# A change to a kernel

A Trainium2 kernel in raw Bass. Each change is traced through the code before it is run; then its result is given, and at the end why.

## The inputs

The reference program's inputs, by name, type and shape:

~~~text
x: float32 [32, 32, 128]
cond_64: float32 [32, 64]
fside_16xSxS_0: float32 [16, 32, 32]
mask_BxS_bk0: bool [32, 32]
mask_BxS_bf1: bool [32, 32]
L0_cond_wt: float32 [8, 128]
L0_cond_wg: float32 [8, 64]
L0_cond_w_gate: float32 [8, 128, 64]
L0_cond_w_up: float32 [8, 128, 64]
L0_cond_w_down: float32 [8, 64, 128]
L0_cond_sw_gate: float32 [128, 128]
L0_cond_sw_up: float32 [128, 128]
L0_cond_sw_down: float32 [128, 128]
L0_ffn_w_gate: float32 [128, 8]
L0_ffn_b_gate: float32 [8]
L0_ffn_W1: float32 [8, 128, 512]
L0_ffn_b1: float32 [8, 512]
L0_ffn_W2: float32 [8, 512, 128]
L0_ffn_b2: float32 [8, 128]
L1_cond_g_in: float32 [128]
L1_cond_null_attn_bias: float32 [16]
L1_cond_Wq: float32 [128, 1024]
L1_cond_Wkv: float32 [128, 128]
L1_cond_Wo: float32 [1024, 128]
L1_cond_g_out: float32 [128]
L1_ffn_gate_w: float32 [8, 128]
L1_ffn_w1: float32 [512, 8, 128]
L1_ffn_b1: float32 [8, 512]
L1_ffn_w2: float32 [128, 8, 512]
L1_ffn_b2: float32 [8, 128]
L2_cond_g_norm: float32 [128]
L2_cond_Wq: float32 [128, 1024]
L2_cond_Wkv: float32 [128, 128]
L2_cond_q_scale: float32 [64]
L2_cond_k_scale: float32 [64]
L2_cond_null_attn_bias: float32 [16]
L2_cond_w0: float32 [1, 128]
L2_cond_b0: float32 [128]
L2_cond_g0: float32 [128]
L2_cond_w1: float32 [128, 128]
L2_cond_b1: float32 [128]
L2_cond_g1: float32 [128]
L2_cond_w2: float32 [128, 16]
L2_cond_b2: float32 [16]
L2_cond_Wout: float32 [1024, 128]
L2_cond_g_out: float32 [128]
L2_ffn_ln1_w: float32 [128]
L2_ffn_ln1_b: float32 [128]
L2_ffn_ln2_w: float32 [128]
L2_ffn_ln2_b: float32 [128]
L2_ffn_w_qkv: float32 [128, 384]
L2_ffn_b_qkv: float32 [384]
L2_ffn_w_o: float32 [128, 128]
L2_ffn_b_o: float32 [128]
L2_ffn_w_gate: float32 [128, 8]
L2_ffn_w1: float32 [8, 128, 512]
L2_ffn_b1: float32 [8, 512]
L2_ffn_w2: float32 [8, 512, 128]
L2_ffn_b2: float32 [8, 128]
L3_cond_wt: float32 [8, 128]
L3_cond_wg: float32 [8, 64]
L3_cond_w_gate: float32 [8, 128, 64]
L3_cond_w_up: float32 [8, 128, 64]
L3_cond_w_down: float32 [8, 64, 128]
L3_cond_sw_gate: float32 [128, 128]
L3_cond_sw_up: float32 [128, 128]
L3_cond_sw_down: float32 [128, 128]
L3_ffn_router_w: float32 [8, 128]
L3_ffn_gate_w: float32 [8, 128, 256]
L3_ffn_gate_b: float32 [8, 256]
L3_ffn_up_w: float32 [8, 128, 256]
L3_ffn_up_b: float32 [8, 256]
L3_ffn_down_w: float32 [8, 256, 128]
L3_ffn_down_b: float32 [8, 128]
~~~

## The kernel

This version passes the check below. Parts that the changes do not touch are left out, as marked.

~~~python
from contextlib import ExitStack
import numpy as np
import concourse.bass as bass
from concourse import mybir
ALU = mybir.AluOpType
ACT = mybir.ActivationFunctionType
F32 = mybir.dt.float32
F16 = mybir.dt.float16
U8 = mybir.dt.uint8
U32 = mybir.dt.uint32
AX_X = mybir.AxisListType.X
P = 128
BATCH = 32
SEQ = 32
TOK = BATCH * SEQ
TILES = TOK // P
HALF = 512
# ... lines 18 to 20 left out
KEYS = SEQ + 1
LN_EPS = 1e-5
FFN_KINDS = {
    0: dict(gated=False, chunks=4, func=ACT.Relu),
    1: dict(gated=False, chunks=4, func=ACT.Gelu_apprx_tanh),
    2: dict(gated=False, chunks=4, func=ACT.Gelu_apprx_tanh),
    3: dict(gated=True, chunks=2, func=ACT.Silu),
}
ROUTERS = {
    "cond0": dict(keep=2, norm=True, eps=1e-20, scale=0.5),
    "ffn0": dict(keep=1, norm=False, eps=0.0, scale=1.0),
    "ffn1": dict(keep=2, norm=False, eps=0.0, scale=1.0),
    "ffn2": dict(keep=2, norm=True, eps=0.0, scale=1.0),
    "cond3": dict(keep=2, norm=True, eps=1e-20, scale=0.5),
    "ffn3": dict(keep=2, norm=True, eps=1e-9, scale=1.0),
}
STAGES = ["cond0", "ffn0", "res0", "pre1", "att1", "post1", "ffn1", "res1", "pre2", "att2", "post2",
          "ln1", "self2", "ln2", "ffn2", "res2", "cond3", "ffn3", "res3"]
def expert_cols(kind):
    c = kind["chunks"]
    n_up = 2 if kind["gated"] else 1
    weights = n_up * c * P + c * P
    return weights, weights + 1 + n_up * c
COND_CHUNKS = 5
# ... lines 45 to 55 stand in the diff
        ("cond0_wg", 8), ("cond3_wg", 8), ("condT", BATCH), ("ffn0_brow", 8), ("ones_row", P),
        ("pre1_g", 1), ("post1_g", 1), ("pre2_g", 1), ("post2_g", 1), ("ln1_g", 1), ("ln1_b", 1), ("ln2_g", 1),
        ("ln2_b", 1), ("nk1", 1), ("nv1", 1), ("nv2", 1), ("qs2", 1), ("ks2", 1),
        ("bq", 1), ("bk", 1), ("bo", 1), ("relw1", P), ("relw2", 16), ("relb2", 1),
    ]:
# ... lines 61 to 64 left out
ROWS = {}
def _row_layout():
    at = 0
    for name, n in [("relw0", P), ("relb0", P), ("relg0", P), ("relb1", P), ("relg1", P), ("nvrow", 64), ("bv", P)]:
# ... lines 69 to 71 left out
N_ROWS = _row_layout()
N_ATT = TOK + P + 64 + 8 * P
Q_ORDER = [(half, g2, h4) for half in range(2) for g2 in range(2) for h4 in range(4)]
Q_BANKS = (3, 5, 6)
N_SELF = 3 * P + 4 * P
class Chain:
# ... lines 78 to 82 left out
    def wait(self):
        self.eng.wait_ge(self.sem, self.n)
    def step(self, ins):
        self.done(ins)
        self.wait()
# ... lines 88 to 95 left out
def splits_at(kind, k, first=False, last=False):
# ... lines 97 to 104 left out
def interleave(st):
    if FFN_KINDS[int(st[3])]["gated"]:
        return dict(mask=0, weights=0, copy=1, transpose=2, spread=3, pieces=4)
    return dict(mask=0, weights=1, copy=4, transpose=4, spread=6, pieces=2)
# ... lines 109 to 113 left out
def signals_of(st):
    if family(st) == "moe":
# ... lines 116 to 121 left out
        return dict(logits=1, lg_sb=1, ex=1, w16=1, wT=1, wTsb=1, spread=wide, spread_sb=wide, split=1,
                    w_dma0=16 * n, w_dma1=16 * second, w_hi0=2 * n, w_hi1=2 * second, w_split0=2 * n,
                    w_split1=2 * second,
                    gate=steps if cond or gated else 0, up=steps, act=steps, hid=steps, down=steps, wtd=outs, acc=outs,
                    rep=1 if cond else 0, weighed=steps - 2 if cond else 0,
# ... lines 127 to 135 stand in the diff
    def __init__(self, sems, before, out):
        self.sems, self.before = dict(sems, out=out), dict(before, out=0)
    def __getitem__(self, name):
        return self.sems[name]
    def at(self, name, n):
        return self.sems[name], n + self.before[name]
def build_program(nc, dram, out, stages=None):
    stages = STAGES if stages is None else stages
    with ExitStack() as ctx:
# ... lines 145 to 149 left out
        rows = sb("rows", [P, N_ROWS])
# ... lines 151 to 155 left out
        keep_mask = sb("keep_mask", [P, BATCH * KEYS])
# ... lines 157 to 172 left out
        big = sb("big", [P, 8 * TOK])
        q2 = sb("q2", [P, 4 * TOK])
# ... lines 175 to 177 left out
        vself = oT[:, 8 * 512:16 * 512]
        bm = sb("bm", [P, TILES * 16 * KEYS])
# ... lines 180 to 190 left out
        rq = sb("rq", [P, BATCH * 4])
# ... lines 192 to 200 left out
        psum = ctx.enter_context(nc.psum_tensor("psum", [P, 8, HALF], F32))
        def sm(name, lo=0, n=None, p=P):
            at, width = SMALL[name]
            n = width - lo if n is None else n
            return small[0:p, at + lo:at + lo + n]
        def rw(name, p=P):
            at, width = ROWS[name]
            return rows[0:p, at:at + width]
        ident = sm("ident")
# ... lines 210 to 215 left out
        for st in stages:
            stage_out = sem(f"{st}_out")
            if st[:3] == "res":
                S[st] = Signals({}, {}, stage_out)
                continue
            fam = family(st)
            if fam not in shared:
# ... lines 223 to 229 stand in the diff
        rel_s = {n: sem(f"rel_{n}") for n in ("h0", "t0", "t0s", "m1", "h1", "t1", "t1s", "m2", "sb", "sq", "si")}
        use_rel = "att2" in stages
        prev = {}
        before = None
        for st in stages:
# ... lines 235 to 237 left out
        for st in stages:
# ... lines 239 to 256 left out
        at = resid
        for st in stages:
# ... lines 259 to 284 left out
        def _(sp):
# ... lines 286 to 290 left out
            sp.dma_start(rows[:, :], dram["rows"].broadcast_to([P, N_ROWS])).then_inc(c_rows, 16)
# ... lines 292 to 300 left out
            if first_att:
                sp.dma_start(att_w[:, :], dram[f"{first_att}_w"])\
                    .then_inc(c_attw1 if first_att == "att1" else c_attw2, 16)
# ... lines 304 to 333 left out
        def _(pool):
            chain = Chain(pool, pool_chain)
            if "moe" in shared:
                for n in AHEAD_OF:
                    pool.sem_inc(shared["moe"][n], AHEAD)
            def attention_masks(layer):
                s = S[f"att{layer}"]
                if layer == 2 and "att1" in stages:
                    pool.memset(kbd[:, :], 0.0).then_inc(s["zeroed"], 1)
                else:
                    chain.step(pool.memset(vbd[:, :], 0.0))
                    pool.memset(kbd[:, :], 0.0).then_inc(s["zeroed"], 1)
# ... lines 346 to 349 left out
                if layer == 2:
                    pool.wait_ge(c_relr, 64)
                    if "att1" in stages:
                        pool.wait_ge(*S["att1"].at("biased", 2 * TILES))
# ... lines 354 to 357 left out
                keys = mask_f[:, :].rearrange("p (b k) -> p b k", k=KEYS)
                chain.step(pool.memset(mask_f[:, :], 0.0))
                src = mask_u8[:, (layer - 1) * TOK:layer * TOK].rearrange("p (b k) -> p b k", k=SEQ)
                chain.step(pool.tensor_scalar(keys[:, :, 0:SEQ], src, -1.0, -MASKED, ALU.add, ALU.mult))
                chain.step(pool.tensor_tensor(brow[:, layer - 1, :, :], brow[:, layer - 1, :, :],
                                              sm("causal").rearrange("p (g k) -> p g k", k=KEYS), ALU.add))
                for t in range(TILES):
                    for g2 in range(2):
                        b = brow[:, layer - 1, 2 * g2:2 * g2 + 2, :].unsqueeze(1).broadcast_to([P, 4, 2, KEYS])
                        m = keys[:, 4 * t:4 * t + 4, :].unsqueeze(2).broadcast_to([P, 4, 2, KEYS])
                        o = bm[:, (2 * t + g2) * 8 * KEYS:(2 * t + g2 + 1) * 8 * KEYS]
                        pool.tensor_tensor(o.rearrange("p (b q k) -> p b q k", b=4, q=2), b, m, ALU.add)\
# ... lines 370 to 384 stand in the diff
                        s3 = s_sb[:, (t + 1) % 3, :].rearrange("p (a k) -> p a k", k=KEYS)
                        pool.tensor_tensor(s3, s3, red[:, 0, (t + 1) % 2, :].unsqueeze(2).broadcast_to([P, 16, KEYS]),
                                           ALU.subtract).then_inc(s["sub"], 1)
                    if t < 0:
                        continue
                    pool.wait_ge(*s.at("rsum", t + 1))
                    if t >= 2:
                        pool.wait_ge(*s.at("pt", t - 1))
                    for g2 in range(2):
                        o = p_sb[:, t % 2, g2 * 256:(g2 + 1) * 256].rearrange("p (q b k) -> p b q k", q=2, b=4)
                        e = s_sb[:, t % 3, g2 * 8 * KEYS:(g2 + 1) * 8 * KEYS].rearrange("p (b q k) -> p b q k", b=4, q=2)
                        w = red[:, 1, t % 2, 8 * g2:8 * g2 + 8].rearrange("p (b q) -> p b q", b=4).unsqueeze(3)\
                            .broadcast_to([P, 4, 2, SEQ])
                        pool.tensor_tensor(o, e[:, :, :, 0:SEQ], w, ALU.mult).then_inc(s["p"], 1)
            def self_attention(st):
                s = S[st]
                for t in range(TILES):
                    pool.wait_ge(*s.at("rsum", t + 1))
                    if t >= 2:
                        pool.wait_ge(*s.at("pt", t - 1))
# ... lines 405 to 408 left out
                    pool.tensor_tensor(o, e, w, ALU.mult).then_inc(s["p"], 1)
# ... lines 410 to 459 left out
            for st in stages:
# ... lines 461 to 463 left out
                if st == "self2":
                    s = S[st]
                    if "att2" in stages:
                        pool.wait_ge(*S["att2"].at("wo", 2))
                    chain.step(pool.memset(q2[:, :], 0.0))
                    pool.memset(vself, 0.0).then_inc(s["zeroed"], 1)
# ... lines 470 to 475 left out
        def _(pe):
            mm = pe.matmul
# ... lines 478 to 503 left out
            def spread(st, first, n):
# ... lines 505 to 508 left out
                for k in range(first, first + n):
# ... lines 510 to 512 left out
                    mm(psum[:, 6 + k % 2, :], sel16[:, (off + e) * P:(off + e + 1) * P],
                       wT16[:, half * HALF:(half + 1) * HALF], start=True, stop=True).then_inc(s["spread"], 1)
# ... lines 515 to 596 left out
            def layer_norm(st):
# ... lines 598 to 603 left out
                for t in (0, 4, 1, 5, 2, 6, 3, 7):
                    pe.wait_ge(*s.at("norm" if t < 4 else "norm_act", t % 4 + 1))
                    last = pe.transpose(psum[:, 2 + t // 4, (t % 4) * P:(t % 4 + 1) * P], tok[:, t, :], ident)
                    if t % 4 == 3:
                        last.then_inc(s["back"], 1)
            def attention(st):
                s = S[st]
                layer = int(st[3])
                src = SRC[st]
                pe.wait_ge(c_attw1 if layer == 1 else c_attw2, 16)
                Wq, Wk, Wv = att_w[:, 0:TOK], att_w[:, TOK:TOK + P], att_w[:, TOK + P:TOK + P + 64]
                Wo = att_w[:, TOK + P + 64:].rearrange("p (c n) -> p c n", c=8)
                for half in range(2):
                    mm(psum[:, half, :], Wk, src[:, half * HALF:(half + 1) * HALF], start=True, stop=True)\
                        .then_inc(s["k"], 1)
                for t in range(TILES):
                    last = mm(psum[:, 2, t * 64:(t + 1) * 64], src[:, t * P:(t + 1) * P], Wv, start=True, stop=True)
                last.then_inc(s["v"], 1)
                def key_norms():
                    pe.wait_ge(*s.at("sq", 1))
                    for k in range(3):
# ... lines 625 to 641 stand in the diff
                        pe.wait_ge(*s.at("q_sb", k - 2))
                    mm(psum[:, Q_BANKS[k % 3], :], Wq[:, c * P:(c + 1) * P], src[:, half * HALF:(half + 1) * HALF],
# ... lines 644 to 652 stand in the diff
                def scores(t):
                    if t >= 2:
                        pe.wait_ge(*s.at("biased", 2 * t - 2))
                    for g2 in range(2):
                        bank = (0, 1, 2, 5)[2 * (t % 2) + g2]
                        for b in range(4):
                            n = 4 * t + b
                            last = mm(psum[:, bank, b * 66:(b + 1) * 66],
                                      big[:, (g2 * BATCH + n) * P:(g2 * BATCH + n + 1) * P],
                                      kbd[:, n * 66:(n + 1) * 66], start=True, stop=True)
                    last.then_inc(s["sc"], 1)
                def transposes(t):
                    pe.wait_ge(*s.at("p", 2 * t + 2))
                    if t >= 2:
                        pe.wait_ge(*s.at("pt_sb", t - 1))
                    for g in range(4):
                        last = pe.transpose(psum[:, 6 + t % 2, g * P:(g + 1) * P], p_sb[:, t % 2, g * P:(g + 1) * P],
                                            ident)
                    last.then_inc(s["pt"], 1)
                def contexts(t):
                    pe.wait_ge(*s.at("pt_sb", t + 1))
                    if t >= 1:
                        pe.wait_ge(*s.at("o", 4 * t))
                    for bp in range(2):
                        v0 = t * 256 + bp * P
                        mm(psum[:, 3 + bp, :], vbd[:, v0:v0 + P], pT[:, t % 2, :], start=True, stop=True)\
                            .then_inc(s["pv"], 1)
                o = oT[:, :].rearrange("p (n c i) -> p c n i", c=8, i=SEQ)
                def project(half, pairs):
                    for c in pairs:
                        last = mm(psum[:, half, :], Wo[:, c, :], o[:, c, 16 * half:16 * half + 16, :],
                                  start=c == 0, stop=c == 7)
                    if c == 7:
# ... lines 686 to 694 stand in the diff
                    if t < TILES:
                        transposes(t)
                    if t >= 1:
                        contexts(t - 1)
                    if t == 6:
# ... lines 700 to 704 left out
            def self_attention(st):
# ... lines 706 to 708 left out
                for half in range(2):
                    for k in range(2):
                        mm(psum[:, 2 * k + half, :], self_w[:, k * P:(k + 1) * P], src[:, half * HALF:(half + 1) * HALF],
                           start=True, stop=True).then_inc(s["qkv"], 1)
                for t in range(TILES):
                    last = mm(psum[:, 4 + t // 4, (t % 4) * P:(t % 4 + 1) * P], src[:, t * P:(t + 1) * P],
                              self_w[:, 2 * P:3 * P], start=True, stop=True)
                last.then_inc(s["qkv"], 1)
                pe.wait_ge(*s.at("q_sb", 1))
                pe.wait_ge(*s.at("k_sb", 1))
                km = q2[:, :].rearrange("p (g t) -> p g t", g=4)
                def scores(t):
                    if t >= 2:
                        pe.wait_ge(*s.at("sub", t - 1))
                    for b in range(4):
                        n = 4 * t + b
                        last = mm(psum[:, t % 2, b * P:(b + 1) * P], big[:, n * P:(n + 1) * P],
                                  km[:, :, n * SEQ:(n + 1) * SEQ], start=True, stop=True)
                    last.then_inc(s["sc"], 1)
                def transposes(t):
                    pe.wait_ge(*s.at("p", t + 1))
                    if t >= 2:
                        pe.wait_ge(*s.at("pt_sb", t - 1))
                    for g in range(4):
                        last = pe.transpose(psum[:, 2 + t % 2, g * P:(g + 1) * P], p_sb[:, t % 2, g * P:(g + 1) * P],
                                            ident)
                    last.then_inc(s["pt"], 1)
# ... lines 736 to 742 stand in the diff
                        v0 = (t * 4 + g) * P
                        last = mm(psum[:, 4 + t % 2, g * P:(g + 1) * P], pT[:, t % 2, g * P:(g + 1) * P],
                                  vself[:, v0:v0 + P], start=True, stop=True)
                    last.then_inc(s["pv"], 1)
                def context_transpose(t):
# ... lines 748 to 750 left out
                    pe.transpose(psum[:, 6 + t % 2, 0:P], tok[:, t, :], ident).then_inc(s["ct"], 1)
# ... lines 752 to 764 left out
                for b in range(4):
# ... lines 766 to 769 left out
                    last.then_inc(s["wo"], 1)
            def relative_bias():
                pe.wait_ge(rel_s["h0"], 1)
                pe.transpose(psum[:, 0, 0:63], rel[0:63, 0, :], sm("ident", 0, 63, 63)).then_inc(rel_s["t0"], 1)
                pe.wait_ge(rel_s["t0s"], 1)
                mm(psum[0:63, 1, 0:P], rel[:, 1, 0:63], sm("relw1"), start=True, stop=True).then_inc(rel_s["m1"], 1)
                pe.wait_ge(rel_s["h1"], 1)
                pe.transpose(psum[:, 2, 0:63], rel[0:63, 2, :], sm("ident", 0, 63, 63)).then_inc(rel_s["t1"], 1)
# ... lines 778 to 806 left out
        def _(dve):
# ... lines 808 to 811 left out
            def router_top(st):
# ... lines 813 to 817 left out
                chain.wait()
                tt(r8(2), r8(0), r8(1)[:, :, 0:1].broadcast_to([P, 8, 8]), ALU.subtract).then_inc(s["lg_sb"], 1)
            def router_mask(st):
# ... lines 821 to 823 left out
                chain.wait()
                chain.step(dve.tensor_copy(rt[:, 6, :], rt_idx[:, :]))
                iota = sm("iota").unsqueeze(1).broadcast_to([P, 8, 8])
# ... lines 827 to 830 left out
                chain.wait()
            def router_weights(st):
                s, r = S[st], ROUTERS[st]
                ex, m0, em = r8(7), r8(3), r8(5)
                dve.wait_ge(*s.at("ex", 1))
# ... lines 836 to 854 left out
            def ffn(st):
# ... lines 856 to 868 left out
                def product(i, k):
# ... lines 870 to 874 left out
                    stt(h32[:, r, :], psum[:, 2 * (k % 2) + 1, :], ub, gate32[:, k % 2, :],
                        ALU.add, ALU.mult).then_inc(s["prod"], 1)
# ... lines 877 to 881 left out
                def weigh(i, y):
# ... lines 883 to 886 left out
                    stt(wtd[:, half, :], psum[:, 4 + half, :], w_bias[:, slot * 12:slot * 12 + 1], w,
                        ALU.add, ALU.mult).then_inc(s["wtd"], 1)
# ... lines 889 to 926 left out
                dve.sem_inc(s["out"], 1)
            def cond_input(st):
                s = S[st]
                dve.tensor_copy(nxt[0:64, :].rearrange("p (b i) -> p b i", i=SEQ),
                                sm("condT", p=64).unsqueeze(2).broadcast_to([64, BATCH, SEQ])).then_inc(s["rep"], 1)
                split_input(st)
            def cond(st, prepared):
# ... lines 934 to 937 left out
                for k in range(2 * COND_CHUNKS + 2):
                    if k < 2 * COND_CHUNKS:
# ... lines 940 to 946 left out
                        stt(h32[:, r, :], psum[:, 2 * (k % 2) + 1, :], 1.0 / WSCALE, h32[:, r, :],
                            ALU.mult, ALU.mult).then_inc(s["prod"], 1)
# ... lines 949 to 957 left out
            def layer_norm(st):
# ... lines 959 to 963 left out
                chain.wait()
# ... lines 965 to 967 left out
                chain.wait()
                dve.sem_inc(s["stats"], 1)
                dve.wait_ge(*s.at("sq", 1))
                chain.step(dve.reciprocal(rstd[:, :], sq8[:, :]))
                stt(nmr[:, :], mv[:, :, 0], -1.0, rstd[:, :], ALU.mult, ALU.mult).then_inc(s["inv"], 1)
                for t in range(TILES // 2):
                    ts(tok[:, t, :], psum[:, t // 4, (t % 4) * P:(t % 4 + 1) * P], mv[:, t, 0:1], rstd[:, t:t + 1],
                       ALU.subtract, ALU.mult).then_inc(s["norm"], 1)
# ... lines 976 to 979 left out
            def attention(st):
                s = S[st]
                layer = int(st[3])
                kv = kbd[:, :].rearrange("p (b q k) -> p b q k", q=2, k=KEYS)
                nk = sm("nk1")
                dve.wait_ge(*s.at("zeroed", 1))
                dve.wait_ge(*s.at("k", 2))
                if layer == 1:
# ... lines 988 to 994 left out
                    chain.wait()
                    dve.sem_inc(s["kk"], 1)
                else:
# ... lines 998 to 1002 left out
                    chain.step(dve.tensor_copy(k33[:, :, SEQ], nk.broadcast_to([P, BATCH])))
                    tt(oT[:, 2 * TOK:2 * TOK + BATCH * KEYS], flat, flat, ALU.mult).then_inc(s["sq"], 1)
                    dve.wait_ge(*s.at("k_sb", 1))
                    nrm = oT[:, 4 * TOK:4 * TOK + BATCH * KEYS]
                    chain.step(ts(nrm, nrm, 1e-12, None, ALU.max))
                    chain.step(dve.reciprocal(nrm, nrm))
                    chain.step(tt(flat, flat, nrm, ALU.mult))
                    chain.step(ts(flat, flat, sm("qs2"), sm("ks2"), ALU.mult, ALU.mult))
# ... lines 1011 to 1013 left out
                    chain.wait()
                    dve.sem_inc(s["kk"], 1)
                dve.wait_ge(*s.at("v", 1))
                vb = vbd[:, :].rearrange("p (t b d) -> p t b d", b=4, d=64)
                for b in range(4):
                    r = slice(32 * b, 32 * b + 32)
                    chain.done(tt(vb[r, :, b, :], psum[r, 2, :].rearrange("p (t d) -> p t d", d=64),
                                  rw("nvrow")[r, :].unsqueeze(1).broadcast_to([32, TILES, 64]), ALU.subtract))
# ... lines 1022 to 1027 stand in the diff
                    chain.step(ts(r, r, 1e-12, None, ALU.max))
                    chain.step(dve.reciprocal(r, r))
                    chain.step(ts(r, r, 8.0, None, ALU.mult))
                dve.wait_ge(*s.at("bm", 2 * TILES))
                for t in range(-1, TILES):
                    if t + 1 < TILES:
                        n = t + 1
                        if layer == 2 and n % 4 == 0:
                            query_scales(n // 4)
                        dve.wait_ge(*s.at("sc", n + 1))
                        if n >= 3:
                            dve.wait_ge(*s.at("p", 2 * (n - 3) + 2))
                        for g2 in range(2):
                            sl = s_sb[:, n % 3, g2 * 8 * KEYS:(g2 + 1) * 8 * KEYS]
                            table = bm[:, (2 * n + g2) * 8 * KEYS:(2 * n + g2 + 1) * 8 * KEYS]
                            src = psum[:, (0, 1, 2, 5)[2 * (n % 2) + g2], 0:8 * KEYS]
                            if layer == 2:
                                w = rqv[:, g2, 4 * n:4 * n + 4, :].rearrange("p b q -> p (b q)").unsqueeze(2)\
                                    .broadcast_to([P, 8, KEYS])
                                chain.step(tt(sl.rearrange("p (a k) -> p a k", k=KEYS),
                                              src.rearrange("p (a k) -> p a k", k=KEYS), w, ALU.mult))
# ... lines 1049 to 1051 left out
                        s3 = s_sb[:, n % 3, :].rearrange("p (a k) -> p a k", k=KEYS)
                        dve.reduce_max(red[:, 0, n % 2, :], s3, AX_X).then_inc(s["rowmax"], 1)
                    if 0 <= t < TILES:
                        dve.wait_ge(*s.at("ex", t + 1))
                        if t >= 2:
                            dve.wait_ge(*s.at("p", 2 * (t - 2) + 2))
                        s3 = s_sb[:, t % 3, :].rearrange("p (a k) -> p a k", k=KEYS)
                        total = red[:, 1, t % 2, :]
                        chain.step(dve.reduce_sum(total, s3, AX_X))
                        dve.reciprocal(total, total).then_inc(s["rsum"], 1)
# ... lines 1062 to 1087 stand in the diff
                        dve.wait_ge(*s.at("sc", n + 1))
                        if n >= 3:
                            dve.wait_ge(*s.at("p", n - 2))
                        s3 = s_sb[:, n % 3, 0:512].rearrange("p (a k) -> p a k", k=SEQ)
                        src = psum[:, n % 2, :].rearrange("p (a k) -> p a k", k=SEQ)
# ... lines 1093 to 1098 stand in the diff
                            dve.wait_ge(*s.at("p", t - 1))
                        s3 = s_sb[:, t % 3, 0:512].rearrange("p (a k) -> p a k", k=SEQ)
                        total = red[:, 1, t % 2, :]
                        chain.step(dve.reduce_sum(total, s3, AX_X))
                        dve.reciprocal(total, total).then_inc(s["rsum"], 1)
                    if t >= 1:
                        m = t - 1
                        dve.wait_ge(*s.at("pv", m + 1))
# ... lines 1107 to 1110 left out
                        chain.wait()
                        dve.sem_inc(s["c"], 1)
                x = keep[:, :].rearrange("p (t b i) -> p t b i", b=4, i=SEQ)
                for b in range(4):
                    dve.wait_ge(*s.at("wo", b + 1))
                    stt(x[:, :, b, :], psum[:, b, 0:256].rearrange("p (t i) -> p t i", i=SEQ), sm("bo"),
                        x[:, :, b, :], ALU.add, ALU.add).then_inc(s["out"], 1)
            def relative_layer(k):
# ... lines 1119 to 1128 left out
                dve.sem_inc(rel_s["sq"], 1)
                dve.wait_ge(rel_s["sq"], 2 * k + 2)
                chain.step(dve.reciprocal(r0, q))
                chain.step(ts(a, a, m[:, 0:1], r0, ALU.subtract, ALU.mult))
                tt(a, a, rw(g_name, n), ALU.mult).then_inc(rel_s["si"], 1)
# ... lines 1134 to 1167 left out
        def _(act):
            chain = Chain(act, act_chain)
            fn = act.activation
            def preload(func):
                chain.step(fn(table_probe[:, :], sm("eps"), func))
            def router(st):
# ... lines 1174 to 1176 left out
                fn(rt[:, 7, :], rt[:, 2, :], ACT.Exp).then_inc(s["ex"], 1)
# ... lines 1178 to 1214 left out
            def ffn(st):
# ... lines 1216 to 1231 left out
                def high_of_product(i, k):
# ... lines 1233 to 1235 left out
                    fn(h_hi[:, r, :], h32[:, r, :], ACT.Copy, scale=1.0 / WSCALE).then_inc(s["high"], 1)
# ... lines 1237 to 1269 left out
            def cond(st):
                s = S[st]
                router(st)
                for k in range(2 * COND_CHUNKS + 2):
# ... lines 1274 to 1281 left out
                    if k >= 2:
# ... lines 1283 to 1289 left out
                        fn(h_hi[:, j % RING, :], h32[:, j % RING, :], ACT.Copy).then_inc(s["high"], 1)
                for half in range(2):
                    act.wait_ge(*s.at("down", 2 * COND_CHUNKS - 1 + half))
                    fn(DST[st][:, half * HALF:(half + 1) * HALF], psum[:, 4 + half, :], ACT.Copy,
                       scale=1.0 / WSCALE).then_inc(s["out"], 1)
            def layer_norm(st):
                s = S[st]
                preload(ACT.Sqrt)
                act.wait_ge(*s.at("stats", 1))
                fn(sq8[:, :], mv[:, :, 1], ACT.Sqrt, bias=sm("eps")).then_inc(s["sq"], 1)
                act.wait_ge(*s.at("inv", 1))
                for t in range(TILES // 2, TILES):
                    fn(tok[:, t, :], psum[:, t // 4, (t % 4) * P:(t % 4 + 1) * P], ACT.Identity,
                       bias=nmr[:, t:t + 1], scale=rstd[:, t:t + 1]).then_inc(s["norm_act"], 1)
                act.wait_ge(*s.at("back", 1))
                kw = dict(bias=sm(f"{st}_b")) if st[:2] == "ln" else {}
                fn(DST[st][:, 0:HALF], psum[:, 2, :], ACT.Identity, scale=sm(f"{st}_g"), **kw).then_inc(s["out"], 1)
            def attention(st):
                s = S[st]
# ... lines 1309 to 1320 stand in the diff
                    if layer == 2 and k == 6:
                        act.wait_ge(*s.at("ssq", 1))
                        for n in range(3):
                            chain.done(fn(oT[:, 4 * TOK + n * 352:4 * TOK + (n + 1) * 352],
                                          psum[:, (0, 1, 7)[n], 0:352], ACT.Sqrt))
                        chain.wait()
                        act.sem_inc(s["k_sb"], 1)
                if layer == 2:
# ... lines 1329 to 1331 left out
                for t in range(-1, TILES + 1):
                    if t + 1 < TILES:
                        act.wait_ge(*s.at("sub", t + 2))
                        e = s_sb[:, (t + 1) % 3, :]
                        fn(e, e, ACT.Exp).then_inc(s["ex"], 1)
                    if 0 <= t < TILES:
                        act.wait_ge(*s.at("pt", t + 1))
                        if t >= 2:
                            act.wait_ge(*s.at("pv", 2 * t - 2))
                        fn(pT[:, t % 2, :], psum[:, 6 + t % 2, :], ACT.Copy).then_inc(s["pt_sb"], 1)
                    if t >= 1:
                        act.wait_ge(*s.at("pv", 2 * t))
                        o = oT[:, :].rearrange("p (t m b g x) -> p t m b g x", t=TILES, m=2, b=2, g=2)
                        for b in range(2):
                            for par in range(2):
                                r, to = slice(64 * b, 64 * b + 64), slice(64 * par, 64 * par + 64)
                                src = psum[r, 3:5, :].rearrange("p m (g q x) -> p m g q x", g=2, q=2)[:, :, :, par, :]
                                fn(o[to, t - 1, :, b, :, :], src, ACT.Identity, bias=sm("nv1")[r, :])\
                                    .then_inc(s["o"], 1)
                for half in range(2):
                    act.wait_ge(*s.at("wo", half + 1))
                    fn(DST[st][:, half * HALF:(half + 1) * HALF], psum[:, half, :], ACT.Copy).then_inc(s["out"], 1)
                if layer == 1 and "att2" in stages:
                    act.wait_ge(*s.at("wo", 2))
                    act.dma_start(att_w[:, :], dram["att2_w"]).then_inc(c_attw2, 16)
            def self_attention(st):
# ... lines 1358 to 1365 stand in the diff
                                      bias=sm("bk")[r, :]))
                chain.wait()
                act.sem_inc(s["k_sb"], 1)
                preload(ACT.Exp)
                for t in range(-1, TILES + 2):
                    if t + 1 < TILES:
                        act.wait_ge(*s.at("sub", t + 2))
                        e = s_sb[:, (t + 1) % 3, 0:512]
                        fn(e, e, ACT.Exp, scale=float(8.0 ** -0.5)).then_inc(s["ex"], 1)
                    if 0 <= t < TILES:
                        act.wait_ge(*s.at("pt", t + 1))
                        if t >= 2:
                            act.wait_ge(*s.at("pv", t - 1))
                        fn(pT[:, t % 2, :], psum[:, 2 + t % 2, :], ACT.Copy).then_inc(s["pt_sb"], 1)
                    if t >= 2:
                        m = t - 2
                        act.wait_ge(*s.at("ct", m + 1))
                        fn(oT[:, m * P:(m + 1) * P], psum[:, 6 + m % 2, 0:P], ACT.Copy).then_inc(s["ct_sb"], 1)
            def relative_layer(k):
                n = 63
                preload(ACT.Sqrt)
                act.wait_ge(rel_s["sq"], 2 * k + 1)
                fn(sq8[0:n, 0:1], mv[0:n, 0, 1:2], ACT.Sqrt, bias=sm("eps", p=n)).then_inc(rel_s["sq"], 1)
                preload(ACT.Silu)
                act.wait_ge(rel_s["si"], k + 1)
                fn(rel[0:n, 2 * k, :], rel[0:n, 4, :], ACT.Silu).then_inc(rel_s["h1" if k else "h0"], 1)
            def relative_table():
                act.wait_ge(rel_s["m2"], 1)
                for part in range(2):
                    fn(relT[:, part * HALF:(part + 1) * HALF], psum[0:16, 3 + part, :], ACT.Identity,
                       bias=sm("relb2", p=16)).then_inc(rel_s["sb"], 1)
            def first_split(st, k):
                if st[:4] == "cond":
# ... lines 1399 to 1401 left out
                    fn(w_hi[:, lo:hi], w_stage[:, lo:hi], ACT.Copy).then_inc(S[st]["w_hi0"], 1)
# ... lines 1403 to 1431 left out
                else:
                    layer_norm(st)
def constants():
    c = {}
    c["ident"] = np.eye(P)
# ... lines 1437 to 1443 stand in the diff
    causal[:, :, 0:SEQ] = np.where(future, MASKED, 0.0)[:, None, :]
    c["causal"] = causal.reshape(P, 4 * KEYS)
    pos = np.zeros((P, 1))
    pos[0:63, 0] = 31.0 - np.arange(63)
    c["posm"] = pos
    c["ones_row"] = np.ones((P, P))
    return c
def lay_out(i):
    f = np.float32
    def a(name):
        return np.asarray(i[name])
    def col(v):
        return v.reshape(-1, 1)
    def full(v, n=1):
        v = v.reshape(-1, n) if v.ndim == 1 else v
        o = np.zeros((P, v.shape[1]), f)
# ... lines 1460 to 1463 left out
    twice = lambda v: col(np.concatenate([v, v]))
    for layer in (0, 3):
# ... lines 1466 to 1486 left out
    for name, (at, n) in SMALL.items():
# ... lines 1488 to 1490 left out
    rows = np.concatenate([r[n] for n in ROWS]).reshape(1, N_ROWS)
# ... lines 1492 to 1503 left out
    for layer in (1, 2):
        brow[:, :, layer - 1, :, SEQ] = a(f"L{layer}_cond_null_attn_bias")[hh][:, None, :]
    d["brow"] = brow.reshape(P, 2 * 4 * KEYS)
    for layer in (0, 3):
# ... lines 1508 to 1520 left out
        return np.concatenate(parts, axis=2)
# ... lines 1522 to 1527 left out
    for layer, wo in ((1, "Wo"), (2, "Wout")):
# ... lines 1529 to 1533 left out
    wo = a("L2_ffn_w_o").reshape(4, 4, 8, P).transpose(0, 2, 1, 3).reshape(32, 4 * P)
# ... lines 1535 to 1550 left out
~~~

## The check

Each version is built for the chip and then run in the instruction-level simulator with its race detector on. The run must end, and the outputs must be finite and agree with the reference within bounds. A version can fail by a data race, a semaphore race, a deadlock, NaN or inf, wrong values, a read of memory that it has not written, or a refusal by the build. The simulator fills memory that was never written with NaN and refuses most reads of bytes that still belong to an earlier tile.

## Change 1, to the kernel above

~~~diff
--- before.py
+++ after.py
@@ -45,11 +45,12 @@
 COND_COLS = COND_CHUNKS * 3 * P
 COND_PARTS = [(0, 2 * 3 * P), (2 * 3 * P, COND_COLS)]
 COND_SPREAD = {3: (0, 3), 4: (3, 3), 5: (6, 2)}
+HEADSEL = 3 * SEQ + 2
 SMALL = {}
 def _small_layout():
     at = 0
     for name, n in [
-        ("ident", P), ("iota", 8), ("eps", 1), ("headmask", 4), ("ones_pair", 2), ("ones_block", P), ("causal", 4 * KEYS),
+        ("ident", P), ("iota", 8), ("eps", 1), ("headmask", 4), ("headsel", HEADSEL + P), ("ones_block", P), ("causal", 4 * KEYS),
         ("posm", 1),
         ("cond0_router", 8), ("cond3_router", 8), ("ffn0_router", 8), ("ffn1_router", 8),
         ("ffn2_router", 8), ("ffn3_router", 8),
@@ -127,9 +128,9 @@
                     prod=steps if cond or gated else 0, high=steps if cond or gated else 0)
     if family(st) == "att":
         return dict(q=16, q_sb=16, k=2, kk=1, v=1, v_sb=1, sc=8, biased=16, rowmax=8, sub=8, ex=8, rsum=8, p=16,
-                    pt=8, pt_sb=8, pv=16, o=32, wo=2, zeroed=1, bm=16, sq=1, ssq=1, k_sb=1, q2=16, ss=4, rq=2)
+                    pt=8, pt_sb=8, pv=16, o=32, wo=2, zeroed=1, bm=16, sq=1, ssq=1, k_sb=1, q2=16, ss=16, ss_rows=2, rq=2)
     if family(st) == "self":
-        return dict(zeroed=1, qkv=5, q_sb=1, k_sb=1, v_sb=1, sc=8, sub=8, ex=8, rsum=8, p=8, pt=8, pt_sb=8, pv=8, c=8,
+        return dict(zeroed=1, qkv=5, q_sb=1, k_sb=1, v_sb=2, sc=8, sub=8, ex=8, rsum=8, p=8, pt=8, pt_sb=8, pv=8, c=8,
                     ct=8, ct_sb=8, wo=4)
     return dict(tr=2, stats=1, sq=1, inv=1, norm=4, norm_act=4, back=2)
 class Signals:
@@ -223,7 +224,7 @@
                 shared[fam] = {n: sem(f"{fam}_{n}") for n in signals_of(st)}
                 count[fam] = {n: AHEAD if n in AHEAD_OF else 0 for n in signals_of(st)}
             S[st] = Signals(shared[fam], count[fam], stage_out)
-            mine = {n: 0 if st == "att1" and n in ("sq", "ssq", "k_sb", "q2", "ss", "rq") else k
+            mine = {n: 0 if st == "att1" and n in ("sq", "ssq", "k_sb", "q2", "ss", "ss_rows", "rq") else k
                     for n, k in signals_of(st).items()}
             count[fam] = {n: count[fam][n] + k for n, k in mine.items()}
         dve_chain, act_chain, pool_chain = sem("dve_chain"), sem("act_chain"), sem("pool_chain")
@@ -370,15 +371,6 @@
                             .then_inc(s["bm"], 1)
             def attention(st):
                 s = S[st]
-                if st == "att2":
-                    slots = q2[:, :].rearrange("p (s b h i) -> p s h b i", s=2, h=4, i=SEQ)
-                    queries = big[:, :].rearrange("p (g b h i) -> p g h b i", g=2, h=4, i=SEQ)
-                    for k, (half, g2, h4) in enumerate(Q_ORDER):
-                        pool.wait_ge(*s.at("q_sb", k + 1))
-                        if k >= 8 and k % 4 == 0:
-                            pool.wait_ge(*s.at("ss", k // 4 - 1))
-                        q = queries[:, g2, h4, 16 * half:16 * half + 16, :]
-                        pool.tensor_tensor(slots[:, (k // 4) % 2, h4, :, :], q, q, ALU.mult).then_inc(s["q2"], 1)
                 for t in range(-1, TILES):
                     if t + 1 < TILES:
                         pool.wait_ge(*s.at("rowmax", t + 2))
@@ -625,17 +617,14 @@
                         last = mm(psum[:, (0, 1, 7)[k], 0:352], sm("ones_block"), k_square[:, k * 352:(k + 1) * 352],
                                   start=True, stop=True)
                     last.then_inc(s["ssq"], 1)
-                def query_norms(group, first, n):
-                    half, g2 = group // 2, group % 2
-                    if first == 0:
-                        pe.wait_ge(*s.at("q2", 4 * group + 4))
+                def query_norm(k):
+                    half, g2, h4 = Q_ORDER[k]
+                    pe.wait_ge(*s.at("q2", k + 1))
+                    if k == 8:
                         pe.wait_ge(*s.at("k_sb", 1))
-                    for b in range(16 * half + first, 16 * half + first + n):
-                        at, slot = (g2 * BATCH + b) * 2, (group % 2) * 16 + b % 16
-                        last = mm(psum[:, (4, 7)[half], at:at + 2], q2[:, slot * P:(slot + 1) * P], sm("ones_pair"), start=True,
-                                  stop=True)
-                    if first + n == 16:
-                        last.then_inc(s["ss"], 1)
+                    window = sm("headsel", HEADSEL - (SEQ * h4 + 2 * g2), P)
+                    mm(psum[:, (4, 7)[half], :], window, q2[:, (k % 4) * HALF:(k % 4 + 1) * HALF],
+                       start=k % 8 == 0, stop=k % 8 == 7).then_inc(s["ss"], 1)
                 for k, (half, g2, h4) in enumerate(Q_ORDER):
                     c = 4 * g2 + h4
                     if k >= 3:
@@ -644,9 +633,11 @@
                        start=True, stop=True).then_inc(s["q"], 1)
                     if layer == 2 and k == 4:
                         key_norms()
-                    if layer == 2 and k >= 6:
-                        group, quarter = divmod(k - 6, 4)
-                        query_norms(group, 4 * quarter, 4)
+                    if layer == 2 and k >= 2:
+                        query_norm(k - 2)
+                if layer == 2:
+                    query_norm(14)
+                    query_norm(15)
                 pe.wait_ge(*s.at("q_sb", 16))
                 pe.wait_ge(*s.at("kk", 1))
                 pe.wait_ge(*s.at("v_sb", 1))
@@ -686,9 +677,6 @@
                         last.then_inc(s["wo"], 1)
                 scores(0)
                 scores(1)
-                if layer == 2:
-                    query_norms(2, 8, 8)
-                    query_norms(3, 0, 16)
                 for t in range(TILES + 1):
                     if t + 2 < TILES:
                         scores(t + 2)
@@ -736,7 +724,7 @@
                 def contexts(t):
                     pe.wait_ge(*s.at("pt_sb", t + 1))
                     if t == 0:
-                        pe.wait_ge(*s.at("v_sb", 1))
+                        pe.wait_ge(*s.at("v_sb", 2))
                     if t >= 2:
                         pe.wait_ge(*s.at("c", t - 1))
                     for g in range(4):
@@ -1022,6 +1010,11 @@
                 chain.wait()
                 dve.sem_inc(s["v_sb"], 1)
                 rqv = rq[:, :].rearrange("p (g b q) -> p g b q", g=2, q=2)
+                if layer == 2:
+                    for half in range(2):
+                        dve.wait_ge(*s.at("ss", 8 * half + 8))
+                        dve.transpose(q2[:, (4 + half) * HALF:(5 + half) * HALF], psum[:, (4, 7)[half], :])\
+                            .then_inc(s["ss_rows"], 1)
                 def query_scales(half):
                     dve.wait_ge(*s.at("rq", half + 1))
                     r = rq[:, :].rearrange("p (g h x) -> p g h x", g=2, h=2)[:, :, half, :]
@@ -1062,26 +1055,27 @@
             def self_attention(st):
                 s = S[st]
                 qm = big[:, 0:4 * TOK].rearrange("p (b h i) -> p h b i", h=4, i=SEQ)
-                dve.wait_ge(*s.at("qkv", 4))
                 for half in range(2):
+                    dve.wait_ge(*s.at("qkv", 2 * half + 1))
                     for h in range(4):
                         chain.done(ts(qm[:, h, 16 * half:16 * half + 16, :],
                                       psum[:, half, :].rearrange("p (b i) -> p b i", i=SEQ), sm("bq"), sm("headmask", h, 1),
                                       ALU.add, ALU.mult))
                 chain.wait()
                 dve.sem_inc(s["q_sb"], 1)
-                dve.wait_ge(*s.at("qkv", 5))
-                dve.wait_ge(*s.at("zeroed", 1))
-                vb = vself.rearrange("p (t g b d) -> p t g b d", g=4, b=4, d=32)
-                bv = rw("bv").rearrange("p (g d) -> p g d", g=4)
-                for half in range(2):
+                def values(half):
+                    if half == 0:
+                        dve.wait_ge(*s.at("qkv", 5))
+                        dve.wait_ge(*s.at("zeroed", 1))
+                    vb = vself.rearrange("p (t g b d) -> p t g b d", g=4, b=4, d=32)
+                    bv = rw("bv").rearrange("p (g d) -> p g d", g=4)
                     for b in range(4):
                         r = slice(32 * b, 32 * b + 32)
                         src = psum[r, 4 + half, :].rearrange("p (t g d) -> p t g d", g=4, d=32)
                         chain.done(tt(vb[r, 4 * half:4 * half + 4, :, b, :], src,
                                       bv[r, :, :].unsqueeze(1).broadcast_to([32, 4, 4, 32]), ALU.add))
-                chain.wait()
-                dve.sem_inc(s["v_sb"], 1)
+                    chain.wait()
+                    dve.sem_inc(s["v_sb"], 1)
                 for t in range(-1, TILES + 1):
                     if t + 1 < TILES:
                         n = t + 1
@@ -1093,6 +1087,10 @@
                         chain.step(dve.reduce_max(red[:, 0, n % 2, :], src, AX_X))
                         tt(s3, src, red[:, 0, n % 2, :].unsqueeze(2).broadcast_to([P, 16, SEQ]), ALU.subtract)\
                             .then_inc(s["sub"], 1)
+                    if t == 0:
+                        values(0)
+                    if t == 1:
+                        values(1)
                     if 0 <= t < TILES:
                         dve.wait_ge(*s.at("ex", t + 1))
                         if t >= 2:
@@ -1309,12 +1307,17 @@
                 layer = int(st[3])
                 q = big[:, :].rearrange("p (g b h i) -> p g h b i", g=2, h=4, i=SEQ)
                 def query_roots(half):
-                    act.wait_ge(*s.at("ss", 2 * half + 2))
-                    r = rq[:, :].rearrange("p (g h x) -> p g h x", g=2, h=2)[:, :, half, :]
-                    b = psum[:, (4, 7)[half], 0:128].rearrange("p (g h x) -> p g h x", g=2, h=2)[:, :, half, :]
-                    fn(r, b, ACT.Sqrt).then_inc(s["rq"], 1)
+                    act.wait_ge(*s.at("ss_rows", half + 1))
+                    r = rq[:, :].rearrange("p (g b q) -> p g q b", g=2, q=2)[:, :, :, 16 * half:16 * half + 16]
+                    rows = q2[:, (4 + half) * HALF:(5 + half) * HALF].rearrange("p (b x) -> p x b", x=SEQ)
+                    fn(r, rows[:, 0:4, :].rearrange("p (g q) b -> p g q b", g=2), ACT.Sqrt).then_inc(s["rq"], 1)
                 for k, (half, g2, h4) in enumerate(Q_ORDER):
                     act.wait_ge(*s.at("q", k + 1))
+                    if layer == 2:
+                        if k >= 4:
+                            act.wait_ge(*s.at("ss", k - 3))
+                        fn(q2[:, (k % 4) * HALF:(k % 4 + 1) * HALF], psum[:, Q_BANKS[k % 3], :], ACT.Square)\
+                            .then_inc(s["q2"], 1)
                     fn(q[:, g2, h4, 16 * half:16 * half + 16, :],
                        psum[:, Q_BANKS[k % 3], :].rearrange("p (b i) -> p b i", i=SEQ), ACT.Copy,
                        scale=0.125 if layer == 1 else 1.0).then_inc(s["q_sb"], 1)
@@ -1358,8 +1361,8 @@
                 s = S[st]
                 km = q2[:, :].rearrange("p (g t) -> p g t", g=4)
                 act.wait_ge(*s.at("zeroed", 1))
-                act.wait_ge(*s.at("qkv", 4))
                 for half in range(2):
+                    act.wait_ge(*s.at("qkv", 2 * half + 2))
                     for g in range(4):
                         r = slice(32 * g, 32 * g + 32)
                         chain.done(fn(km[r, g, half * HALF:(half + 1) * HALF], psum[r, 2 + half, :], ACT.Identity,
@@ -1437,7 +1440,7 @@
     c["iota"] = np.tile(np.arange(8.0), (P, 1))
     c["eps"] = np.full((P, 1), LN_EPS)
     c["headmask"] = ((np.arange(P)[:, None] % 32) // 8 == np.arange(4)[None, :])
-    c["ones_pair"] = (np.arange(P)[:, None] // 64 == np.arange(2)[None, :])
+    c["headsel"] = np.arange(HEADSEL + P)[None, :] == HEADSEL + np.arange(P)[:, None] // 64
     c["ones_block"] = (np.arange(P)[:, None] // 64 == np.arange(P)[None, :] // 64)
     future = np.arange(SEQ)[None, :] > (np.arange(P) % SEQ)[:, None]
     causal = np.zeros((P, 4, KEYS))
~~~

### Trace

1. Hunks in order.
 - `headsel` (226 columns) replaces `ones_pair` (2 columns) in `SMALL`.
 - att signals: `ss` 4 to 16, new `ss_rows=2`. self signals: `v_sb` 1 to 2. `ss_rows` joins the names counted 0 in att1.
 - Pool: the squaring block into `q2` is removed.
 - PE: `query_norms` becomes `query_norm(k)`, accumulating in banks 4 and 7. It is called at steps k >= 2, with 14 and 15 after the loop; the two calls after `scores(1)` go.
 - PE self: `contexts(0)` waits `v_sb` 2.
 - DVE: two transposes, bank 4 or 7 into `q2` columns 2048..3071. Self: `qkv` waits split, values moved into the loop.
 - ACT: `query_roots` reads `q2` rows; new Square into a four-slot ring of `q2`; self `qkv` waits split.
 - Constants: the `headsel` matrix.

2. Does the window stay inside `headsel`? `HEADSEL = 98`, width 226. The start is 98-(32*h4+2*g2): 98 for (0,0), and 0 for h4=3, g2=1. The ends are 226 and 128, so all are in range. `c["headsel"]` is one at column 98+p//64; precedence divides before adding. In window coordinates this is column 32*h4+2*g2+p//64, the output partition. Growth is 224 columns, 896 bytes; the total cannot be formed.

3. Values: for k=5, (half 0, g2 1, h4 1), output rows 34 and 35 receive the two 64-row sums and every other row adds zero. Across k=0..7 the rows 32*h4+{0..3} fill. `start=k % 8 == 0` clears bank 4 on k=0 and bank 7 on k=8. Could another start clear these bits midway? Between k=0 and k=7 the other PE outputs are banks 3, 5, 6 and key norms in 0, 1, 7. Between k=8 and k=15 only 3, 5, 6. The groups survive, by the bank-wide clearing in the Trainium skill's PSUM page. All 128 by 512 elements are written, zeros included.

4. The transpose: the skill's VectorE page gives independent 32×32 blocks. Block (h4, b) holds rows x=2*g2+q and columns i; afterwards partition 32*h4+i, column 32*b+x. Scores take 128 columns of `big` ordered (h, i), so the partition matches. `rows` as `p (b x) -> p x b`, slice 0:4, gives [4,16]; split (g q) it is [2,2,16]. `r` is [2,2,16] over (g,q,b) with b in 16*half..+16. `query_scales` slices (g, half, 32), the same bytes. Source PSUM, destination SBUF, both fp32: readable and writable by VectorE. The skill does not state a dtype limit for this transpose, so a small build risk remains.

5. Ring of `q2`, slots k%4. k=0: ACT writes slot 0, no wait; PE `query_norm(0)` waits `q2` 1. k=4: ACT waits `ss` 1, which is norm 0 having read slot 0. k=15: ACT waits `ss` 12, norm 11, slot 3. Each rewrite is behind its reader. Row slots are columns 2048 and 2560, disjoint from 0..2047; `q2` has 4096 columns.

6. Does the new Square read race with PE reusing the Q bank? PE at k=3 rewrites bank 3 after `q_sb` 1; the Square of k=0 was already awaited by `query_norm(0)` at step 2 (`q2` 1). At k=15 the bank held k=12; `q_sb` 13 and `q2` 13 (`query_norm(12)` at step 14) are both met. Before scores, norms 14 and 15 awaited `q2` 16 and PE awaits `q_sb` 16. Both reads are covered.

7. Deadlock among PE, ACT and DVE? PE step 2 waits `q2` 1, produced once `q` 1 exists. ACT step 6 waits `q` 7 and `ss` 3; norm 2 is issued at PE step 4. ACT then waits `ssq`, sent by PE step 4 after DVE's `sq`. PE step 10 (norm 8) waits `k_sb`, sent after ACT step 6, which needs nothing beyond PE step 6. ACT step 15 waits `ss` 12, norm 11 at PE step 13. DVE waits `ss` 8 and 16 after sending `kk` and `v_sb`; PE reaches norm 15 without either of those. No cycle appears.

8. Bank 7: key norms write it at step 4 and ACT reads it before `k_sb`; norm 8 waits `k_sb`. DVE reads it after `ss` 16. The next PE write is `transposes(1)`, after `p` 4. The call sites of `query_roots` are left out (1329-1331), but DVE needs `rq` 2 only at n=4, so is bank 7's transpose done by `p` 4 regardless? VectorE is strict FIFO, and `rsum` 2 comes from DVE instructions after the transpose with chain waits between, so the read has ended. For bank 4, `contexts(0)` waits `pt_sb` 1, behind `p` 2, `rsum` 1 and `rq` 1. Neither bank is touched by two engines at once.

9. Bank 4 before att2: the printed `relative_table` reads banks 3 and 4 on ACT. Norm 0 is behind ACT's first Square, in the same FIFO after any earlier ACT read. Its placement is in left-out lines. Earlier moe reads feed the input of att2 itself.

10. What went with the removed Pool block? Waits on `q_sb` and `ss`. Pool's next work waits `rowmax`, which follows scores and hence `q_sb` 16. Later `q2` use: self2's memset waits `att2` `wo` 2. ACT's root reads feed `rq` 2, used at DVE n=4, upstream of `wo`; the DVE row writes precede them by `ss_rows`. Aliases of `q2` in left-out lines 175-177 cannot be judged.

11. Counts: `ss` gets 16 increments from 16 matmuls, `ss_rows` 2, `q2` 16 from ACT alone. att1 contributes 0 to each, so offsets stay 0. One producer each, in order.

12. self2, `qkv`: PE order is bank 0 (1), bank 2 (2), bank 1 (3), bank 3 (4), values in 4 and 5 (5). DVE waits 1 then 3 for banks 0 and 1; ACT waits 2 then 4 for banks 2 and 3. Correct. DVE overwrites `big` after `qkv` 1, a matmul that ends after att2's PE reads of it.

13. self2 values: `values(0)` runs at t=0 after tile 1's `sub`, `values(1)` at t=1 after tile 2's. `contexts(0)` waits `v_sb` 2. Could DVE await `pv` 1 first? At t=1 `values(1)` precedes the `m=0` wait. DVE at t=1 needs `sc` 3, from `scores(2)`, needing `sub` 1. The PE loop order is left out, but `scores(2)` before `contexts(0)` fits both versions: the old DVE loop too waited `sc` 3 before its t=1 `pv` wait, and `rsum` 1 comes at t=0 without `pv`. If PE instead placed `contexts(0)` before `scores(2)`, DVE would stick at `sc` 3; this is the one new dependence. The attention loop printed in the same form issues `scores(t + 2)` first. `contexts` overwrites banks 4 and 5 only after both value reads; the `zeroed` wait precedes the first `vself` write.

14. Forecast: no fault follows from the printed lines. The riskiest new access is the PE write of bank 7 in `transposes(1)` against the DVE transpose, closed by `pe.wait_ge(*s.at("p", 2 * t + 2))` through `rsum`. Residual doubts are the hidden self2 PE order and the legality of the fp32 transpose. The version is expected to pass.

Verdict before the run: it passes the check (chance of passing: 82 in 100).

### Result

The version passed the check.

## Why change 1 passed

A near version deadlocked:

~~~text
DeadlockException: Deadlock detected!
simulate(): machine quiescent with 55 timeline(s) still parked — deadlock:
  core 0 I-2204: parked on SemWait { wait: SyncWait { sync_type: semaphore, id: 158, ant_name: Some("att_biased"), wait_mode: sem_ge_imm, wait_value: Some(18), wait_reg: None }, receive_overhead_ns: 29 }
  core 0 I-4606: parked on SemWait { wait: SyncWait { sync_type: semaphore, id: 177, ant_name: Some("att_rq"), wait_mode: sem_ge_imm, wait_value: Some(1), wait_reg: None }, receive_overhead_ns: 7 }
[cut]
~~~

From that version to this one:

~~~diff
--- before.py
+++ after.py
@@ -225,5 +225,5 @@
                 count[fam] = {n: AHEAD if n in AHEAD_OF else 0 for n in signals_of(st)}
             S[st] = Signals(shared[fam], count[fam], stage_out)
-            mine = {n: 0 if st == "att1" and n in ("sq", "ssq", "k_sb", "q2", "ss", "rq") else k
+            mine = {n: 0 if st == "att1" and n in ("sq", "ssq", "k_sb", "q2", "ss", "ss_rows", "rq") else k
                     for n, k in signals_of(st).items()}
             count[fam] = {n: count[fam][n] + k for n, k in mine.items()}
~~~

The place most easily broken is the semaphore arithmetic of the new `ss_rows`. `att1` and `att2` share family semaphores, and `Signals.at` adds the family count left by earlier stages. `signals_of` gives `ss_rows=2` for both stages, but `att1` never increments it: the two transposes stand under `if layer == 2`. The line `mine = {n: 0 if st == "att1" and n in (... "ss_rows", "rq") else k` keeps the offset for `att2` at 0, so `act.wait_ge(*s.at("ss_rows", half + 1))` asks for 1 and 2, and the two transposes supply exactly those.

The near version lacks that name. The offset becomes 2, so ACT asks for 3 while at most 2 increments arrive. `query_roots` never signals `rq`. The message fits: I-4606 is parked on `att_rq` at 1, the value of `query_scales(0)`. I-2204 is parked on `att_biased` at 18, which is 16 from `att1` plus 2 from `scores(2)`. The ACT wait itself is not in the printed part of the message, so that link is likely, though the two versions differ only there. The rule comes from the code: a count added to a shared offset must equal the increments the stage really makes.

The trace in hindsight. The forecast was right. Step 11 decided it: `ss_rows` gets 2 increments, and `att1` "contributes 0 to each, so offsets stay 0", the exact entry the near version lacked. Step 7 clears the cycle among PE, ACT and DVE, and its numbers recount correctly. 

The pass settles two doubts within the check: the build takes the fp32 PSUM-to-SBUF transpose of step 4, and the self2 PE order of step 13 does not deadlock. Steps 8, 9, 10 and 13 leaned partly on left-out lines: the call sites of `query_roots`, the placement of `relative_table`, aliases of `q2`, and the self2 loop. The run reported no race there. Behaviour on a chip is not run.

To carry over. When a change adds a semaphore to a table shared by several stages whose waits carry accumulated offsets, check for each earlier stage that the amount counted equals the increments it really makes, including stages that skip the producing branch.
